# A change to a kernel

A Trainium2 kernel in Tile for eight cores. Each change is traced through the code before it is run; then its result is given, and at the end why.

## The reference

~~~python
import numpy as np
import jax
import jax.numpy as jnp
def _softmax(x, axis=-1):
    return jax.nn.softmax(x, axis=axis)
def _gelu(x):
    return jax.nn.gelu(x, approximate=True)
def _silu(x):
    return jax.nn.silu(x)
def _sigmoid(x):
    return jax.nn.sigmoid(x)
def _layernorm(x, axis=-1, eps=1e-05):
    m = jnp.mean(x, axis=axis, keepdims=True)
    v = jnp.var(x, axis=axis, keepdims=True)
    return (x - m) / jnp.sqrt(v + eps)
def _scatter_add(tgt, idx, src, axis=0):
    return tgt.at[idx].add(src)
def _segment_sum(src, seg, n):
    return jax.ops.segment_sum(src, seg, n)
kernel_name = 'mk_seq_postln_d1_jaxref_r4_e8e2b7'
def setup_float32(seed: int=0):
    np.random.seed(seed)
    _w = jnp.asarray
    def _L0_attn_setup():
        import jax, jax.numpy as jnp
        import numpy as np
        EMB = 256
        HEADS = 16
        HEADSIZE = EMB // HEADS
        EPS = 1e-05
        def _layernorm(x, g, b):
            m = jnp.mean(x, axis=-1, keepdims=True)
            v = jnp.mean((x - m) ** 2, axis=-1, keepdims=True)
            return (x - m) * jax.lax.rsqrt(v + EPS) * g + b
        key = jax.random.key(0)
        ks = jax.random.split(key, 6)
        B, T = (4, 512)
        s = 1.0 / np.sqrt(EMB)
        return {'x': jax.random.normal(ks[0], (B, T, EMB), dtype=jnp.float32), 'Wk': jax.random.normal(ks[1], (EMB, EMB), dtype=jnp.float32) * s, 'Wq': jax.random.normal(ks[2], (EMB, EMB), dtype=jnp.float32) * s, 'Wv': jax.random.normal(ks[3], (EMB, EMB), dtype=jnp.float32) * s, 'Wo': jax.random.normal(ks[4], (EMB, EMB), dtype=jnp.float32) * s, 'bo': jnp.zeros((EMB,), dtype=jnp.float32), 'kln_g': jnp.ones((HEADSIZE,), dtype=jnp.float32), 'kln_b': jnp.zeros((HEADSIZE,), dtype=jnp.float32), 'qln_g': jnp.ones((HEADSIZE,), dtype=jnp.float32), 'qln_b': jnp.zeros((HEADSIZE,), dtype=jnp.float32)}
    _L0_attn_in = _L0_attn_setup()
    def _L0_ffn_setup():
        import jax, jax.numpy as jnp
        import numpy as np
        B, T, D, E, FF, K = (4, 256, 256, 8, 512, 2)
        SINKHORN_ITERS = 3
        def _sinkhorn(log_alpha, iters=SINKHORN_ITERS):
            for _ in range(iters):
                log_alpha = log_alpha - jax.nn.logsumexp(log_alpha, axis=-1, keepdims=True)
                log_alpha = log_alpha - jax.nn.logsumexp(log_alpha, axis=-2, keepdims=True)
            gates = jnp.exp(log_alpha)
            return gates / (jnp.sum(gates, axis=-1, keepdims=True) + 1e-08)
        key = jax.random.key(0)
        ks = jax.random.split(key, 7)
        scale = 0.02
        return {'x': jax.random.normal(ks[0], (B, T, D), dtype=jnp.float32), 'router_w': jax.random.normal(ks[1], (E, D), dtype=jnp.float32) * scale, 'router_b': jnp.zeros((E,), dtype=jnp.float32), 'temperature': jnp.ones((1,), dtype=jnp.float32) * 0.5, 'wg': jax.random.normal(ks[2], (E, D, FF), dtype=jnp.float32) * scale, 'wp': jax.random.normal(ks[3], (E, D, FF), dtype=jnp.float32) * scale, 'wo': jax.random.normal(ks[4], (E, FF, D), dtype=jnp.float32) * scale}
    _L0_ffn_in = _L0_ffn_setup()
    _d = {'L0_attn_x': _L0_attn_in['x'], 'L0_attn_Wk': _L0_attn_in['Wk'], 'L0_attn_Wq': _L0_attn_in['Wq'], 'L0_attn_Wv': _L0_attn_in['Wv'], 'L0_attn_Wo': _L0_attn_in['Wo'], 'L0_attn_bo': _L0_attn_in['bo'], 'L0_attn_kln_g': _L0_attn_in['kln_g'], 'L0_attn_kln_b': _L0_attn_in['kln_b'], 'L0_attn_qln_g': _L0_attn_in['qln_g'], 'L0_attn_qln_b': _L0_attn_in['qln_b'], 'L0_ffn_router_w': _L0_ffn_in['router_w'], 'L0_ffn_router_b': _L0_ffn_in['router_b'], 'L0_ffn_temperature': _L0_ffn_in['temperature'], 'L0_ffn_wg': _L0_ffn_in['wg'], 'L0_ffn_wp': _L0_ffn_in['wp'], 'L0_ffn_wo': _L0_ffn_in['wo']}
    _x0 = _d['L0_attn_x']
    _d['L0_attn_x'] = jax.random.normal(jax.random.fold_in(jax.random.key(0), 1), (8, 512, 256), dtype=_x0.dtype)
    del _x0
    return _d
def reference_float32(L0_attn_x, L0_attn_Wk, L0_attn_Wq, L0_attn_Wv, L0_attn_Wo, L0_attn_bo, L0_attn_kln_g, L0_attn_kln_b, L0_attn_qln_g, L0_attn_qln_b, L0_ffn_router_w, L0_ffn_router_b, L0_ffn_temperature, L0_ffn_wg, L0_ffn_wp, L0_ffn_wo):
    def _L0_attn_ref(x, Wk, Wq, Wv, Wo, bo, kln_g, kln_b, qln_g, qln_b):
        import jax, jax.numpy as jnp
        import numpy as np
        EMB = 256
        HEADS = 16
        HEADSIZE = EMB // HEADS
        EPS = 1e-05
        def _layernorm(x, g, b):
            m = jnp.mean(x, axis=-1, keepdims=True)
            v = jnp.mean((x - m) ** 2, axis=-1, keepdims=True)
            return (x - m) * jax.lax.rsqrt(v + EPS) * g + b
        B, T, E = x.shape
        k = jnp.einsum('bte,fe->btf', x, Wk).reshape(B, T, HEADS, HEADSIZE)
        q = jnp.einsum('bte,fe->btf', x, Wq).reshape(B, T, HEADS, HEADSIZE)
        v = jnp.einsum('bte,fe->btf', x, Wv).reshape(B, T, HEADS, HEADSIZE)
        k = _layernorm(k, kln_g, kln_b)
        q = _layernorm(q, qln_g, qln_b)
        scale = E ** (-0.25)
        q = q * scale
        k = k * scale
        dot = jnp.einsum('bihd,bjhd->bhij', q, k)
        causal = jnp.triu(jnp.ones((T, T), dtype=bool), k=1)
        dot = jnp.where(causal, -jnp.inf, dot)
        att = jax.nn.softmax(dot, axis=-1)
        out = jnp.einsum('bhij,bjhd->bihd', att, v).reshape(B, T, E)
        return jnp.einsum('bte,fe->btf', out, Wo) + bo
    def _L0_ffn_ref(x, router_w, router_b, temperature, wg, wp, wo):
        import jax, jax.numpy as jnp
        import numpy as np
        B, T, D, E, FF, K = (4, 256, 256, 8, 512, 2)
        SINKHORN_ITERS = 3
        def _sinkhorn(log_alpha, iters=SINKHORN_ITERS):
            for _ in range(iters):
                log_alpha = log_alpha - jax.nn.logsumexp(log_alpha, axis=-1, keepdims=True)
                log_alpha = log_alpha - jax.nn.logsumexp(log_alpha, axis=-2, keepdims=True)
            gates = jnp.exp(log_alpha)
            return gates / (jnp.sum(gates, axis=-1, keepdims=True) + 1e-08)
        temp = jnp.maximum(temperature, 0.1)
        scores = (jnp.einsum('btd,ed->bte', x, router_w) + router_b) / temp
        gates = _sinkhorn(scores)
        topk_vals, topk_idx = jax.lax.top_k(gates, K)
        topk_gates = topk_vals / (jnp.sum(topk_vals, axis=-1, keepdims=True) + 1e-08)
        g = jax.nn.relu(jnp.einsum('btd,edf->btef', x, wg))
        p = jnp.einsum('btd,edf->btef', x, wp)
        all_out = jnp.einsum('btef,efd->bted', g * p, wo)
        gathered = jnp.take_along_axis(all_out, topk_idx[..., None], axis=2)
        expert_out = jnp.sum(gathered * topk_gates[..., None], axis=2)
        return x + expert_out
    x = L0_attn_x
    x = _layernorm(x + _L0_attn_ref(x, L0_attn_Wk, L0_attn_Wq, L0_attn_Wv, L0_attn_Wo, L0_attn_bo, L0_attn_kln_g, L0_attn_kln_b, L0_attn_qln_g, L0_attn_qln_b), axis=-1)
    x = _layernorm(x + _L0_ffn_ref(x, L0_ffn_router_w, L0_ffn_router_b, L0_ffn_temperature, L0_ffn_wg, L0_ffn_wp, L0_ffn_wo), axis=-1)
    return x
_drawn_inputs = setup_float32
def setup_float32(seed=0):
    import zlib
    import numpy as np
    out = dict(_drawn_inputs(seed))
    spreads = {'L0_attn_bo': (0.0, 0.1),
     'L0_attn_kln_g': (1.0, 0.6),
     'L0_attn_kln_b': (0.0, 0.8),
     'L0_attn_qln_g': (1.0, 0.6),
     'L0_attn_qln_b': (0.0, 0.8),
     'L0_ffn_router_b': (0.0, 0.8)}
    factors = {'L0_ffn_router_w': 5.449, 'L0_ffn_wg': 5.779, 'L0_ffn_wp': 4.774, 'L0_ffn_wo': 4.775}
    for name, (base, spread) in spreads.items():
        noise = np.random.default_rng([zlib.crc32(name.encode()), seed]).standard_normal(out[name].shape)
        drawn = base * np.exp(spread * noise) if base else spread * noise
        out[name] = jnp.asarray(drawn.astype(out[name].dtype))
    for name, factor in factors.items():
        out[name] = (out[name] * factor).astype(out[name].dtype)
    return out
def setup_inputs():
    return {k: jnp.asarray(v).astype(jnp.bfloat16) for k, v in setup_float32(0).items()}
def reference(**inputs):
    out = reference_float32(**{k: v.astype(jnp.float32) for k, v in inputs.items()})
    return jax.tree.map(lambda v: v.astype(jnp.bfloat16), out)
~~~

## The kernel

This version passes the check below. Parts that the changes do not touch are left out, as marked.

~~~python
import concourse.bass as bass
import concourse.tile as tile
from concourse import mybir
F32 = mybir.dt.float32
BF = mybir.dt.bfloat16
I32 = mybir.dt.int32
ALU = mybir.AluOpType
# ... lines 8 to 14 stand in the diff
def input_shard_spec():
    return {"L0_attn_x": (("core_a", "core_b", "hbm"), None, None)}
def kernel(tc, ins, outs):
    nc = tc.nc
    out = outs[0]
    x_d = ins["L0_attn_x"]
    with (
        tc.sbuf_pool(name="const", bufs=1) as cp,
        tc.sbuf_pool(name="wts", bufs=1) as wp_,
# ... lines 24 to 32 stand in the diff
            x_tok = ap_.tile([128, 4, 256], BF, name="x_tok")
            Wsb = {n: wp_.tile([128, 2, 256], BF, name=f"sb_{n}") for n in ("Wk", "Wq", "Wv", "Wo")}
            def load_w(eng, n):
                eng.dma_start(out=Wsb[n][:], in_=ins["L0_attn_" + n].rearrange("(b p) e -> p b e", p=128))
            p4 = cp.tile([16, 4], BF, name="p4")
            def load_p(eng, i):
                n = ("qln_g", "qln_b", "kln_g", "kln_b")[i]
                eng.dma_start(out=p4[:, i:i + 1], in_=ins["L0_attn_" + n].rearrange("(d o) -> d o", o=1))
# ... lines 41 to 52 left out
            bo_b = cp.tile([128, 256], BF, name="bo_b")
# ... lines 54 to 68 left out
            ident = cp.tile([128, 128], BF, name="ident")
# ... lines 70 to 72 left out
            nc.gpsimd.affine_select(out=ident[:], in_=ident[:], compare_op=ALU.not_equal, fill=1.0, base=0, pattern=[[-1, 128]], channel_multiplier=1)
            nc.gpsimd.affine_select(out=blk[:], in_=blk[:], compare_op=ALU.is_ge, fill=0.0, base=0, pattern=[[-16, 8], [0, 16]], channel_multiplier=1)
            nc.gpsimd.affine_select(out=blk[:], in_=blk[:], compare_op=ALU.is_ge, fill=0.0, base=15, pattern=[[16, 8], [0, 16]], channel_multiplier=-1)
            blk2 = blk[:].rearrange("p a b -> p (a b)")
            epsc = cp.tile([128, 1], F32, name="epsc")
            nc.vector.memset(epsc[:], EPS)
            mhalf = cp.tile([128, 1], F32, name="mhalf")
            nc.vector.memset(mhalf[:], -0.5)
            va = ap_.tile([128, 4, 16, 17], BF, name="va")
# ... lines 82 to 90 stand in the diff
            nc.vector.tensor_copy(r16[:], ident[0:16, 0:16].unsqueeze(1).to_broadcast([16, 8, 16]))
            identf = cp.tile([128, 128], F32, name="identf")
            nc.gpsimd.tensor_copy(identf[:], ident[:])
            aTs = ap_.tile([128, 2, 512], BF, name="aTs")
            nc.gpsimd.memset(aTs[:], 0.0)
            def bank(pool, tag, name, dt=F32):
                return pool.tile([128, 512 if dt == F32 else 1024], dt, name=name, tag=tag)
# ... lines 98 to 109 stand in the diff
            def wT_cen(n, pw):
                for k in range(2):
                    for fb in range(2):
                        nc.tensor.matmul(pw[:, k * 256 + fb * 128:k * 256 + fb * 128 + 128], lhsT=Wsb[n][:, fb, k * 128:(k + 1) * 128], rhs=cen[:], start=True, stop=True, skip_group_check=True)
# ... lines 114 to 120 stand in the diff
                cp_eng(WT[n][:].rearrange("p k f -> p (k f)"), pw)
            kT = [ap_.tile([128, 512], BF, name=f"kT{c}") for c in range(2)]
            qm = [ap_.tile([128, 4, 8, 128], BF, name=f"qm{c}") for c in range(2)]
            nt = {}
            def qk_mm(n, c, pq):
                for k in range(2):
                    nc.tensor.matmul(pq, lhsT=WT[n][:, k, c * 128:(c + 1) * 128], rhs=xT[:, k, :], start=(k == 0), stop=(k == 1))
                sq = wk.tile([128, 512], BF, name="sq")
                nc.scalar.activation(sq[:], pq, ACTF.Square)
                nt[n, c] = [pq, sq]
            def qk_var(n, c, pv):
                nc.tensor.matmul(pv, lhsT=blk2, rhs=nt[n, c][1][:], start=True, stop=True)
                rs = wk.tile([128, 512], F32, name="rs", bufs=2)
# ... lines 134 to 136 left out
            def qk_mul(n, c):
                pq, _, rs = nt[n, c]
# ... lines 139 to 147 left out
            def v_part(h, pv):
                for i in range(2):
                    b = 2 * h + i
                    for k in range(2):
                        nc.tensor.matmul(pv[:, i * 256:i * 256 + 256], lhsT=xT[:, k, b * 128:(b + 1) * 128], rhs=WT["Wv"][:, k, :], start=(k == 0), stop=(k == 1), skip_group_check=True)
                nc.scalar.copy(va[:, 2 * h:2 * h + 2, :, 0:16], pv.rearrange("p (b h d) -> p b h d", b=2, d=16))
# ... lines 154 to 175 left out
            wT_plain("Wo", nc.vector.tensor_copy)
# ... lines 177 to 180 left out
            k_fin(0)
            q_fin(0, (2, 3), nc.vector)
            qk_var("Wq", 1, bank(ps_m, "m", "vq1")[:])
            qk_var("Wk", 1, bank(ps_m, "m", "vk1")[:])
# ... lines 185 to 198 stand in the diff
            itemp = cp.tile([128, 1], F32, name="itemp")
            nitemp = cp.tile([128, 1], F32, name="nitemp")
            rbt = cp.tile([128, 8], F32, name="rbt")
            srw = cp.tile([128, 8], F32, name="srw")
            def router_setup():
                prw = ps_m.tile([128, 2, 8], BF, name="prw", tag="m")
# ... lines 205 to 211 stand in the diff
                nc.vector.tensor_copy(srw[:], psr[:])
                nc.vector.tensor_scalar(out=itemp[:], in0=tmp_b[:], scalar1=0.1, scalar2=None, op0=ALU.max)
                nc.vector.reciprocal(itemp[:], itemp[:])
# ... lines 215 to 221 stand in the diff
            nc.gpsimd.affine_select(out=triu[:], in_=onesb[:], compare_op=ALU.is_ge, fill=0.0, base=0, pattern=[[1, 128]], channel_multiplier=-1)
            iota = cp.tile([128, 128], BF, name="iota")
            pio = ps_m.tile([128, 128], F32, name="pio", tag="m")
            nc.tensor.matmul(pio[:], lhsT=onesb[:], rhs=triu[:], start=True, stop=True)
            nc.vector.tensor_copy(iota[:], pio[:])
            prs = cp.tile([1, 4, 16], F32, name="prs")
            nc.gpsimd.tensor_tensor(out=prs[:], in0=prow[:], in1=prow[:], op=ALU.mult)
            pm = cp.tile([1, 4], F32, name="pm")
            nc.vector.tensor_reduce(out=pm[:, 0:2], in_=prs[:, 0:2, :], axis=AX.X, op=ALU.max)
            nc.vector.tensor_reduce(out=pm[:, 2:4], in_=prs[:, 2:4, :], axis=AX.X, op=ALU.add)
            nc.vector.tensor_scalar(out=pm[:, 0:2], in0=pm[:, 0:2], scalar1=20.0, scalar2=None, op0=ALU.mult)
            nc.vector.scalar_tensor_tensor(out=pm[:, 0:2], in0=pm[:, 2:4], scalar=5.0, in1=pm[:, 0:2], op0=ALU.mult, op1=ALU.add)
# ... lines 234 to 240 stand in the diff
        cm = ap_.tile([8, 4], F32, name="cm")
        IBS = (1, 0, 2, 3)
        banks = [(ib, cg, j) for ib in IBS for cg in range(4) for j in range(ib, -1, -1)]
        Pt = {}
        def do_S(u):
            ib, cg, j = banks[u]
            c, hg = cg // 2, cg % 2
            st = bank(ps_s, "s", "st")
# ... lines 249 to 255 left out
        pob = {}
        def do_AV(ib, cg):
            if cg == 0:
                pob[ib] = bank(ps_o, "o", "pob")
            for a in range(4):
                h = 4 * cg + a
                for j in range(ib + 1):
                    nc.tensor.matmul(pob[ib][:, h * 17:h * 17 + 17], lhsT=Pt[ib, cg, j][:, a * 128:(a + 1) * 128], rhs=va[:, j, h, :], start=(j == 0), stop=(j == ib), skip_group_check=True)
        ch = {}
        def ch0(ib):
            pv = pob[ib][:, 0:272].rearrange("p (h d) -> p h d", d=17)
            rc = wk.tile([128, 16], F32, name="rc")
            nc.vector.reciprocal(rc[:], pv[:, :, 16])
            at = wk.tile([128, 16, 16], BF, name="at")
            nc.vector.tensor_tensor(out=at[:], in0=pv[:, :, 0:16], in1=rc[:].unsqueeze(2).to_broadcast([128, 16, 16]), op=ALU.mult)
# ... lines 271 to 321 stand in the diff
        def ch4(ib):
            cs = slice(ib * 128, ib * 128 + 128)
            ex = wk.tile([128, 8], F32, name="ex")
            es = wk.tile([128, 1], F32, name="es")
# ... lines 326 to 365 stand in the diff
            cmx = wk.tile([8, 1], F32, name="cmx")
# ... lines 367 to 403 stand in the diff
                for k in range(2):
                    nc.tensor.matmul(dst[:, f * n:(f + 1) * n], lhsT=w[e // 2][:, e % 2, k, f * 128:(f + 1) * 128], rhs=rhs(k), start=(k == 0), stop=(k == 1), skip_group_check=True)
        def dense(b, e, late):
            pool, tag = (ps_s, "s") if late else (ps_m, "m")
            xr = lambda k: x1T[:, k, b * 128:b * 128 + 128]
            pg = bank(pool, tag, "pg")
            ffn_mm(pg, wg, e, xr, 128)
            rg = wk.tile([128, 512], BF, name="rg")
            pp = bank(pool, tag, "pp")
            ffn_mm(pp, wpj, e, xr, 128)
            h = wk.tile([128, 512], BF, name="h")
            if late:
                nc.scalar.activation(rg[:], pg[:], ACTF.Relu)
                pb = wk.tile([128, 512], BF, name="pb")
                nc.scalar.copy(pb[:], pp[:])
                nc.gpsimd.tensor_tensor(out=h[:], in0=rg[:], in1=pb[:], op=ALU.mult)
# ... lines 420 to 426 stand in the diff
        def dense_store(b, e, late):
# ... lines 428 to 476 stand in the diff
            pc2 = wk.tile([1, 2, NS], F32, name="pc2")
            nc.vector.tensor_tensor(out=pc2[:], in0=cn[:, 0:4:2, DENSE:8], in1=cn[:, 1:4:2, DENSE:8], op=ALU.add)
            t = wk.tile([1, 4], F32, name="flt")
            nc.vector.tensor_reduce(out=t[:, 0:1], in_=pc2[:], axis=AX.XY, op=ALU.max)
            nc.vector.tensor_reduce(out=t[:, 1:2], in_=cn[:], axis=AX.XY, op=ALU.add)
            nc.vector.tensor_scalar(out=t[:, 0:1], in0=t[:, 0:1], scalar1=CAP + 0.5, scalar2=None, op0=ALU.is_ge)
# ... lines 483 to 485 left out
        def slow_attention():
            for ib in range(4):
                J = (ib + 1) * 128
                po = bank(ps_o, "o", "po_s")
                for h in range(16):
                    c, a = h // 8, h % 8
                    st = bank(ps_s, "s", "st_s")
                    nc.tensor.matmul(st[:, 0:J], lhsT=qm[c][:, ib, a, :], rhs=kT[c][:, 0:J], start=True, stop=True)
                    sf = wk.tile([128, 512], F32, name="sf", bufs=2)
                    nc.vector.tensor_copy(sf[:, 0:J], st[:, 0:J])
                    nc.gpsimd.affine_select(out=sf[:, J - 128:J], in_=sf[:, J - 128:J], compare_op=ALU.is_ge, fill=-3.0e38, base=0, pattern=[[-1, 128]], channel_multiplier=1)
                    nm = wk.tile([128, 2], F32, name="nm_s")
                    nc.vector.tensor_reduce(out=nm[:, 0:1], in_=sf[:, 0:J], axis=AX.X, op=ALU.max, negate=True)
                    pe = wk.tile([128, 512], BF, name="pe_s", bufs=2)
# ... lines 500 to 506 stand in the diff
                    nc.vector.tensor_copy(pT[:, 0:ib + 1], pt[:, 0:ib + 1])
                    for j in range(ib + 1):
# ... lines 509 to 515 stand in the diff
        def exact_mask():
            io8 = wk.tile([128, 8], F32, name="io8", bufs=1)
            nc.vector.tensor_scalar(out=io8[:], in0=iota[:, 0:8], scalar1=1.0, scalar2=None, op0=ALU.subtract)
# ... lines 519 to 525 stand in the diff
                nc.vector.tensor_tensor(out=m2[:, i], in0=io8[:].unsqueeze(1).to_broadcast([128, 4, 8]), in1=ixf[:, :, i:i + 1].to_broadcast([128, 4, 8]), op=ALU.is_equal)
            nc.vector.tensor_tensor(out=maskb[:], in0=m2[:, 0], in1=m2[:, 1], op=ALU.max)
        def general_path():
            slow_attention()
            for c in range(2):
# ... lines 531 to 550 stand in the diff
        nh = [0]
        ysp = [ap_.tile([128, NS, 256], BF, name=f"ysp{p}") for p in range(2)]
        def sparse_gp(p, e):
            xr = lambda k: xs[p][:, k, e, :]
            pg = bank(ps_s, "s", "sg")
            ffn_mm(pg, wg, DENSE + e, xr, CAP)
            pp = bank(ps_s, "s", "sp")
            ffn_mm(pp, wpj, DENSE + e, xr, CAP)
# ... lines 559 to 564 left out
        def sparse_down(p, e, h):
            py = bank(ps_o, "o", "sy")
            for f in range(4):
                nc.tensor.matmul(py[:, 0:256], lhsT=h[:, f, :], rhs=wo[(DENSE + e) // 2][:, e % 2, f, :], start=(f == 0), stop=(f == 3))
            nc.scalar.copy(ysp[p][:, e, :], py[:, 0:256])
        fin = [ap_.tile([128, 256], BF, name=f"fin{b}") for b in range(4)]
        every = [ap_.tile([128, 8, 256], BF, name=f"every{b}") for b in range(4)]
# ... lines 572 to 599 stand in the diff
        rv = nc.values_load(flag[0:1, 0:1], min_val=0, max_val=1, skip_runtime_bounds_check_because="the flag is the result of a comparison, 0 or 1")
        with tc.If(rv > 0):
            general_path()
# ... lines 603 to 610 stand in the diff
            for p in range(2):
                hh = [sparse_gp(p, 0)]
                for e in range(NS):
                    if e + 1 < NS:
                        hh.append(sparse_gp(p, e + 1))
                    sparse_down(p, e, hh[e])
                if p == 0:
                    for b, e in units[EARLY + LATE:]:
                        dense_store(b, e, False)
                for b in (2 * p, 2 * p + 1):
# ... lines 621 to 632 stand in the diff
~~~

## The check

Each version is built for the chip and then run in the instruction-level simulator with its race detector on. The run must end, and the outputs must be finite and agree with the reference within bounds. A version can fail by a data race, a semaphore race, a deadlock, NaN or inf, wrong values, a read of memory that it has not written, or a refusal by the build. The simulator fills memory that was never written with NaN and refuses most reads of bytes that still belong to an earlier tile. Tile gives a tile its slot at its first write; tiles of one tag take their slots in the order in which the code first writes them, while other ready work may be reordered; a deadlock over slots is found when the kernel is built.

## Change 1, to the kernel above

~~~diff
--- before.py
+++ after.py
@@ -8,7 +8,7 @@
 ACTF = mybir.ActivationFunctionType
 AX = mybir.AxisListType
 EPS = 1e-5
-EARLY, LATE = 8, 8
+EARLY, LATE = 4, 12
 DENSE = 4
 CAP = 112
 S_LIMIT2 = 76.0 ** 2
@@ -24,9 +24,8 @@
         tc.sbuf_pool(name="act", bufs=1) as ap_,
         tc.sbuf_pool(name="work", bufs=3) as wk,
         tc.psum_pool(name="ps_s", bufs=3) as ps_s,
-        tc.psum_pool(name="ps_a", bufs=1) as ps_a,
         tc.psum_pool(name="ps_m", bufs=2) as ps_m,
-        tc.psum_pool(name="ps_o", bufs=2) as ps_o,
+        tc.psum_pool(name="ps_o", bufs=3) as ps_o,
     ):
         with tc.manual_schedule(engines={mybir.EngineType.PE, mybir.EngineType.DVE, mybir.EngineType.Activation, mybir.EngineType.Pool}):
             nc.scalar.preload_act_table_set("natural_log_exp_and_others")
@@ -82,9 +81,6 @@
             nc.vector.memset(va[:, :, :, 16:17], 1.0)
             onesf = cp.tile([128, 128], F32, name="onesf")
             nc.vector.memset(onesf[:], 1.0)
-            e0 = cp.tile([128, 128], BF, name="e0")
-            nc.vector.memset(e0[:], 0.0)
-            nc.vector.memset(e0[0:1, :], 1.0)
             cen = cp.tile([128, 128], BF, name="cen")
             nc.vector.tensor_tensor(out=cen[:], in0=ident[:], in1=blk2, op=ALU.subtract)
             r16 = cp.tile([16, 8, 16], BF, name="r16")
@@ -98,12 +94,12 @@
             xT = ap_.tile([128, 2, 512], BF, name="xT")
             WT = {n: wp_.tile([128, 2, 256], BF, name=f"T_{n}") for n in Wsb}
             def warm_mm(n):
-                pwarm = ps_a.tile([128, 512], F32, name="pwarm", tag="a")
+                pwarm = ps_o.tile([128, 512], F32, name="pwarm", tag="o")
                 for _ in range(n):
                     nc.tensor.matmul(pwarm[:], lhsT=warm[:, 0:128], rhs=warm[:], start=True, stop=True, skip_group_check=True)
             warm_mm(5)
             def xT_part(k):
-                pt = ps_o.tile([128, 512], BF, name="pt", tag="o") if k else ps_a.tile([128, 512], BF, name="pt", tag="a")
+                pt = ps_o.tile([128, 512], BF, name="pt", tag="o") if k else ps_o.tile([128, 512], BF, name="pt", tag="o")
                 for b in range(4):
                     nc.tensor.transpose(pt[:, b * 128:(b + 1) * 128], x_tok[:, b, k * 128:(k + 1) * 128], ident[:])
                 (nc.scalar.copy if k else nc.vector.tensor_copy)(xT[:, k, :], pt[:])
@@ -114,7 +110,7 @@
                 nc.vector.tensor_copy(WT[n][:, 0, :], pw[:, 0:256])
                 nc.scalar.copy(WT[n][:, 1, :], pw[:, 256:512])
             def wT_plain(n, cp_eng):
-                pw = bank(ps_a, "a", "pwb")[:, 0:256].bitcast(BF)
+                pw = bank(ps_o, "o", "pwb")[:, 0:256].bitcast(BF)
                 for k in range(2):
                     for fb in range(2):
                         nc.tensor.transpose(pw[:, k * 256 + fb * 128:k * 256 + fb * 128 + 128], Wsb[n][:, fb, k * 128:(k + 1) * 128], ident[:])
@@ -185,14 +181,15 @@
             warm_mm(3)
             q_fin(0, (4, 5), nc.gpsimd)
             q_fin(0, (6, 7), nc.vector)
-            v_part(0, bank(ps_a, "a", "pv0")[:])
+            v_part(0, bank(ps_o, "o", "pv0")[:])
             qk_mul("Wq", 1)
             q_fin(1, (0, 1), nc.vector)
             qk_mul("Wk", 1)
             k_fin(1)
             q_fin(1, (5, 6, 7), nc.gpsimd)
             q_fin(1, (2, 3, 4), nc.vector)
-            rwT = cp.tile([128, 2, 8], F32, name="rwT")
+            wr = cp.tile([128, 2, 2, 8], BF, name="wr")
+            boT = cp.tile([128, 2, 128], BF, name="boT")
             rwTb = cp.tile([128, 2, 8], BF, name="rwTb")
             onesb = cp.tile([128, 128], BF, name="onesb")
             nc.gpsimd.memset(onesb[:], 1.0)
@@ -205,7 +202,17 @@
                 for k in range(2):
                     nc.tensor.transpose(prw[:, k, :], rwb[:, k * 128:(k + 1) * 128], ident[0:8, 0:8])
                 nc.vector.tensor_copy(rwTb[:], prw[:])
-                nc.vector.tensor_copy(rwT[:], rwTb[:])
+                pm = bank(ps_o, "o", "pwr")
+                for f in range(2):
+                    for k in range(2):
+                        nc.tensor.matmul(pm[:, f * 8:f * 8 + 8], lhsT=Wsb["Wo"][:, k, f * 128:(f + 1) * 128], rhs=rwTb[:, k, :], start=(k == 0), stop=(k == 1), skip_group_check=True)
+                pmv = pm[:, 0:16].rearrange("p (f e) -> p f e", f=2)
+                nc.vector.tensor_copy(wr[:, 0], pmv)
+                nc.vector.tensor_tensor(out=wr[:, 1], in0=pmv, in1=wr[:, 0], op=ALU.subtract)
+                pbo = ps_o.tile([128, 2, 128], BF, name="pbo", tag="o")
+                for k in range(2):
+                    nc.tensor.transpose(pbo[:, k, :], bo_b[:, k * 128:(k + 1) * 128], ident[:])
+                nc.vector.tensor_copy(boT[:], pbo[:])
                 psr = ps_m.tile([128, 8], F32, name="psr", tag="m")
                 for k in range(2):
                     nc.tensor.matmul(psr[:], lhsT=onesb[:], rhs=rwTb[:, k, :], start=(k == 0), stop=(k == 1))
@@ -215,7 +222,7 @@
                 nc.vector.tensor_scalar(out=nitemp[:], in0=itemp[:], scalar1=-1.0, scalar2=None, op0=ALU.mult)
                 nc.vector.tensor_scalar(out=rbt[:], in0=rb_b[:], scalar1=itemp[:], scalar2=None, op0=ALU.mult)
             def v_late():
-                v_part(1, bank(ps_a, "a", "pv1")[:])
+                v_part(1, bank(ps_o, "o", "pv1")[:])
             v_late()
             router_setup()
             triu = cp.tile([128, 128], BF, name="triu")
@@ -234,7 +241,11 @@
             nc.vector.tensor_tensor(out=pm[:, 2:3], in0=pm[:, 0:1], in1=pm[:, 1:2], op=ALU.mult)
             bad0 = cp.tile([1, 1], F32, name="bad0")
             nc.vector.tensor_scalar(out=bad0[:], in0=pm[:, 2:3], scalar1=S_LIMIT2 * 256, scalar2=None, op0=ALU.is_ge)
-        x1 = ap_.tile([128, 4, 256], F32, name="x1")
+        def rstd(mv):
+            rs = wk.tile([128, 1], F32, name="bnrs")
+            nc.scalar.activation(rs[:], mv[:, 1:2], ACTF.Ln, bias=epsc[:])
+            nc.scalar.activation(rs[:], rs[:], ACTF.Exp, scale=-0.5)
+            return rs
         x1b = ap_.tile([128, 4, 256], BF, name="x1b")
         x1T = ap_.tile([128, 2, 512], BF, name="x1T")
         la = ap_.tile([128, 4, 8], F32, name="la")
@@ -271,51 +282,41 @@
             ch[ib, "at"] = at
         def ch1(ib):
             cs = slice(ib * 128, ib * 128 + 128)
-            py = ps_a.tile([128, 512], F32, name="py", tag="a")
-            ch[ib, "py"] = py
-            nc.tensor.matmul(py[:, 0:256], lhsT=ident[:], rhs=x_tok[:, ib, :], start=True, stop=False, skip_group_check=True)
-            nc.tensor.matmul(py[:, 0:256], lhsT=ident[:], rhs=bo_b[:], start=False, stop=False, skip_group_check=True)
-            for k in range(2):
-                nc.tensor.matmul(py[:, 256 + k * 128:384 + k * 128], lhsT=ident[:], rhs=xT[:, k, cs], start=False, stop=False, skip_group_check=True)
-                nc.tensor.matmul(py[:, 256 + k * 128:384 + k * 128], lhsT=bo_b[:, k * 128:(k + 1) * 128], rhs=e0[:], start=False, stop=False, skip_group_check=True)
+            po = pob[ib]
+            nc.tensor.matmul(po[:, 0:256], lhsT=ident[:], rhs=x_tok[:, ib, :], start=True, stop=False, skip_group_check=True)
+            nc.tensor.matmul(po[:, 0:256], lhsT=ident[:], rhs=bo_b[:], start=False, stop=False, skip_group_check=True)
             atv = ch[ib, "at"][:].rearrange("p h d -> p (h d)")
-            pt = pob[ib][:, 0:128].bitcast(BF).rearrange("p (k t) -> p k t", k=2)
+            pt = po[:, 256:384].bitcast(BF).rearrange("p (k t) -> p k t", k=2)
             for k in range(2):
                 nc.tensor.transpose(pt[:, k], atv[:, k * 128:(k + 1) * 128], ident[:])
             aT = wk.tile([128, 2, 128], BF, name="aT")
             nc.vector.tensor_tensor(out=aT[:], in0=pt, in1=aTs[:, :, cs], op=ALU.add)
             ch[ib, "aT"] = aT
         def ch2(ib):
-            py, aT = ch[ib, "py"], ch[ib, "aT"]
-            for k in range(2):
-                for f in range(2):
-                    nc.tensor.matmul(py[:, 256 + k * 128:384 + k * 128], lhsT=WT["Wo"][:, f, k * 128:(k + 1) * 128], rhs=aT[:, f, :], start=False, stop=(f == 1), skip_group_check=True)
+            cs = slice(ib * 128, ib * 128 + 128)
+            po, aT = pob[ib], ch[ib, "aT"]
             for f in range(2):
-                nc.tensor.matmul(py[:, 0:256], lhsT=aT[:, f, :], rhs=WT["Wo"][:, f, :], start=False, stop=(f == 1), skip_group_check=True)
-            yT = wk.tile([128, 2, 128], F32, name="yT", bufs=2)
-            nc.scalar.copy(yT[:].rearrange("p k t -> p (k t)"), py[:, 256:512])
-            ch[ib, "yT"] = yT
+                nc.tensor.matmul(po[:, 0:256], lhsT=aT[:, f, :], rhs=WT["Wo"][:, f, :], start=False, stop=(f == 1), skip_group_check=True)
+            pr = po[:, 384:392]
+            parts = [(xT[:, k, cs], rwTb[:, k, :]) for k in range(2)] + [(boT[:, k, :], rwTb[:, k, :]) for k in range(2)]
+            parts += [(aT[:, f, :], wr[:, i, f, :]) for f in range(2) for i in range(2)]
+            for i, (l, r) in enumerate(parts):
+                nc.tensor.matmul(pr, lhsT=l, rhs=r, start=(i == 0), stop=(i == len(parts) - 1), skip_group_check=True)
             st = wk.tile([128, 6], F32, name="bnst")
-            nc.vector.bn_stats(out=st[:], in_=py[:, 0:256])
+            nc.vector.bn_stats(out=st[:], in_=po[:, 0:256])
             mv = wk.tile([128, 2], F32, name="bnmv")
             nc.vector.bn_aggr(out=mv[:], in_=st[:])
-            rs = wk.tile([128, 1], F32, name="bnrs")
-            nc.vector.tensor_tensor(out=rs[:], in0=mv[:, 1:2], in1=epsc[:], op=ALU.add)
-            nc.gpsimd.tensor_tensor(out=rs[:], in0=rs[:], in1=mhalf[:], op=ALU.pow)
-            ch[ib, "mv"], ch[ib, "rs"] = mv, rs
-        def ch3(ib):
-            mv, rs, yT = ch[ib, "mv"], ch[ib, "rs"], ch[ib, "yT"]
-            pr = pob[ib][:, 256:264]
-            for k in range(2):
-                nc.tensor.matmul(pr, lhsT=yT[:, k, :], rhs=rwT[:, k, :], start=(k == 0), stop=(k == 1), skip_group_check=True)
-            nc.vector.tensor_scalar(out=x1[:, ib, :], in0=ch[ib, "py"][:, 0:256], scalar1=mv[:, 0:1], scalar2=rs[:], op0=ALU.subtract, op1=ALU.mult)
-            nc.gpsimd.tensor_copy(x1b[:, ib, :], x1[:, ib, :])
             s0 = wk.tile([128, 8], F32, name="s0")
             nc.vector.scalar_tensor_tensor(out=s0[:], in0=srw[:], scalar=mv[:, 0:1], in1=pr, op0=ALU.mult, op1=ALU.subtract)
+            rs = rstd(mv)
+            ch[ib, "mv"], ch[ib, "rs"], ch[ib, "s0"] = mv, rs, s0
+        def ch3(ib):
+            mv, rs = ch[ib, "mv"], ch[ib, "rs"]
             nrs = wk.tile([128, 1], F32, name="nrs")
             nc.vector.tensor_tensor(out=nrs[:], in0=rs[:], in1=nitemp[:], op=ALU.mult)
+            nc.vector.tensor_scalar(out=x1b[:, ib, :], in0=pob[ib][:, 0:256], scalar1=mv[:, 0:1], scalar2=rs[:], op0=ALU.subtract, op1=ALU.mult)
             s1 = wk.tile([128, 8], F32, name="s1")
-            nc.vector.scalar_tensor_tensor(out=s1[:], in0=s0[:], scalar=nrs[:], in1=rbt[:], op0=ALU.mult, op1=ALU.add)
+            nc.vector.scalar_tensor_tensor(out=s1[:], in0=ch[ib, "s0"][:], scalar=nrs[:], in1=rbt[:], op0=ALU.mult, op1=ALU.add)
             mx = wk.tile([128, 1], F32, name="mx")
             nc.vector.tensor_reduce(out=mx[:], in_=s1[:], axis=AX.X, op=ALU.max, negate=True)
             ch[ib, "s1"], ch[ib, "mx"] = s1, mx
@@ -326,40 +327,38 @@
             nc.scalar.activation(ex[:], ch[ib, "s1"][:], ACTF.Exp, bias=ch[ib, "mx"][:], accum_out=es[:])
             nc.scalar.activation(es[:], es[:], ACTF.Ln)
             ch[ib, "es"] = es
-            pt = pob[ib][:, 0:128].bitcast(BF).rearrange("p (k t) -> p k t", k=2)
+            pt = pob[ib][:, 256:384].bitcast(BF).rearrange("p (k t) -> p k t", k=2)
             for k in range(2):
                 nc.tensor.transpose(pt[:, k], x1b[:, ib, k * 128:(k + 1) * 128], ident[:])
             nc.vector.tensor_copy(x1T[:, :, cs], pt)
         def ch5(ib):
             nc.vector.tensor_scalar(out=la[:, ib, :], in0=ch[ib, "s1"][:], scalar1=ch[ib, "mx"][:], scalar2=ch[ib, "es"][:], op0=ALU.add, op1=ALU.subtract)
         def ch6(ib):
-            pl = pob[ib][0:8, 128:256]
+            pl = pob[ib][0:8, 0:128]
             nc.tensor.transpose(pl, la[:, ib, :], identf[:])
             nc.vector.tensor_reduce(out=cm[:, ib:ib + 1], in_=pl, axis=AX.X, op=ALU.max)
         def run_attention():
             todo = {}
             n = len(banks)
-            CH = ((0, ch0), (2, ch1), (4, ch2), (7, ch3), (10, ch4), (11, ch5), (12, ch6))
-            start, freed = -9, [0, 0]
+            CH = ((0, ch0), (2, ch1), (4, ch2), (6, ch3), (8, ch4), (9, ch5), (10, ch6))
+            start, freed = -9, [0, 0, 0]
             for ib in IBS:
                 for cg in range(4):
-                    step = max(max(u for u in range(n) if banks[u][:2] == (ib, cg)) + 3, freed[-2])
+                    step = max(max(u for u in range(n) if banks[u][:2] == (ib, cg)) + 3, freed[-3])
                     todo.setdefault(step, []).append((do_AV, (ib, cg)))
-                start = max(step + 1, start + 6)
+                start = step + 1
                 for i, f in CH:
                     todo.setdefault(start + i, []).append((f, (ib,)))
-                freed.append(start + 13)
-            for u in range(start + 13):
+                freed.append(start + 11)
+            for u in range(start + 11):
                 if u < n:
                     do_S(u)
                 for f, a in todo.get(u, ()):
                     f(*a)
         A = ap_.tile([128, 4, 8], F32, name="A")
-        B = ap_.tile([128, 4, 8], F32, name="B")
-        G = ap_.tile([128, 4, 8], F32, name="G")
+        G = ap_.tile([128, 4, 8], BF, name="G")
         maskb = ap_.tile([128, 4, 8], BF, name="maskb")
         v8 = ap_.tile([128, 4, 8], F32, name="v8")
-        rden = ap_.tile([128, 4], F32, name="rden")
         def b48(ap):
             return ap.unsqueeze(2).to_broadcast([128, 4, 8])
         def sinkhorn():
@@ -367,37 +366,43 @@
             nc.vector.tensor_reduce(out=cmx[:], in_=cm[:], axis=AX.X, op=ALU.max)
             cmb = wk.tile([8, 128], F32, name="cmb")
             nc.vector.tensor_copy(cmb[:], cmx[:].to_broadcast([8, 128]))
-            pc = ps_a.tile([128, 8], F32, name="pc", tag="a")
+            pc = ps_o.tile([128, 8], F32, name="pc", tag="o")
             nc.tensor.matmul(pc[:], lhsT=cmb[:], rhs=identf[0:8, 0:8], start=True, stop=True)
             nc.vector.tensor_tensor(out=la[:], in0=la[:], in1=pc[:].unsqueeze(1).to_broadcast([128, 4, 8]), op=ALU.subtract)
             nc.scalar.activation(A[:], la[:], ACTF.Exp)
-            r, rs = None, None
             for it in range(3):
-                pcs = ps_a.tile([128, 8], F32, name="pcs", tag="a")
-                for b in range(4):
-                    lhsT = onesf[:] if it == 0 else r[:, b:b + 1].to_broadcast([128, 128])
-                    nc.tensor.matmul(pcs[:], lhsT=lhsT, rhs=A[:, b, :], start=(b == 0), stop=(b == 3))
+                if it > 0:
+                    rs = wk.tile([128, 4], F32, name="rsum")
+                    nc.vector.tensor_reduce(out=rs[:], in_=A[:], axis=AX.X, op=ALU.add)
+                    nc.vector.reciprocal(rs[:], rs[:])
+                    nc.vector.tensor_tensor(out=A[:], in0=A[:], in1=b48(rs[:]), op=ALU.mult)
+                pcs = ps_o.tile([128, 4, 8], F32, name="pcs", tag="o")
+                nc.tensor.matmul(pcs[:], lhsT=onesf[:], rhs=A[:], start=True, stop=True)
                 c = wk.tile([128, 8], F32, name="c")
-                nc.vector.reciprocal(c[:], pcs[:])
-                nc.vector.tensor_tensor(out=B[:], in0=A[:], in1=c[:].unsqueeze(1).to_broadcast([128, 4, 8]), op=ALU.mult)
-                if it < 2:
-                    rs = wk.tile([128, 4], F32, name="rsum")
-                    nc.vector.tensor_reduce(out=rs[:], in_=B[:], axis=AX.X, op=ALU.add)
-                    r = wk.tile([128, 4], F32, name="rrec")
-                    nc.vector.reciprocal(r[:], rs[:])
+                nc.vector.tensor_reduce(out=c[:], in_=pcs[:].rearrange("p b e -> p e b"), axis=AX.X, op=ALU.add)
+                nc.vector.reciprocal(c[:], c[:])
+                nc.vector.tensor_tensor(out=A[:], in0=A[:], in1=c[:].unsqueeze(1).to_broadcast([128, 4, 8]), op=ALU.mult)
             for b in range(4):
-                nc.vector.max(out=v8[:, b, :], in_=B[:, b, :])
-            nc.vector.tensor_tensor(out=maskb[:], in0=B[:], in1=v8[:, :, 1:2].to_broadcast([128, 4, 8]), op=ALU.is_ge)
-            return rs
-        def gates(rs):
+                nc.vector.max(out=v8[:, b, :], in_=A[:, b, :])
+            nc.vector.tensor_tensor(out=maskb[:], in0=A[:], in1=v8[:, :, 1:2].to_broadcast([128, 4, 8]), op=ALU.is_ge)
+        def gates():
             s3 = wk.tile([128, 4], F32, name="s3")
-            nc.vector.tensor_reduce(out=s3[:], in_=B[:], axis=AX.X, op=ALU.add)
-            nc.vector.scalar_tensor_tensor(out=s3[:], in0=rs[:], scalar=1e-8, in1=s3[:], op0=ALU.mult, op1=ALU.add)
+            nc.vector.tensor_reduce(out=s3[:], in_=A[:], axis=AX.X, op=ALU.add)
+            nc.vector.tensor_scalar(out=s3[:], in0=s3[:], scalar1=1e-8, scalar2=1e-8, op0=ALU.add, op1=ALU.mult)
+            rden = wk.tile([128, 4], F32, name="rden")
             nc.vector.tensor_tensor(out=rden[:], in0=v8[:, :, 0], in1=v8[:, :, 1], op=ALU.add)
-            nc.vector.scalar_tensor_tensor(out=rden[:], in0=s3[:], scalar=1e-8, in1=rden[:], op0=ALU.mult, op1=ALU.add)
+            nc.vector.tensor_tensor(out=rden[:], in0=rden[:], in1=s3[:], op=ALU.add)
+            gt = wk.tile([128, 4, 8], F32, name="gt")
             nc.vector.reciprocal(rden[:], rden[:])
-            nc.vector.tensor_tensor(out=G[:], in0=B[:], in1=b48(rden[:]), op=ALU.mult)
-            nc.vector.tensor_tensor(out=G[:], in0=G[:], in1=maskb[:], op=ALU.mult)
+            nc.vector.tensor_tensor(out=gt[:], in0=A[:], in1=b48(rden[:]), op=ALU.mult)
+            nc.vector.tensor_tensor(out=G[:], in0=gt[:], in1=maskb[:], op=ALU.mult)
+        def layernorm(y, dst):
+            st = wk.tile([128, 6], F32, name="bnst")
+            nc.vector.bn_stats(out=st[:], in_=y[:])
+            mv = wk.tile([128, 2], F32, name="bnmv")
+            nc.vector.bn_aggr(out=mv[:], in_=st[:])
+            rs = rstd(mv)
+            nc.vector.tensor_scalar(out=dst, in0=y[:], scalar1=mv[:, 0:1], scalar2=rs[:], op0=ALU.subtract, op1=ALU.mult)
         ysb = ap_.tile([128, 4, DENSE, 256], BF, name="ysb")
         def ffn_mm(dst, w, e, rhs, n):
             for f in range(4):
@@ -420,7 +425,7 @@
             else:
                 nc.vector.tensor_scalar(out=rg[:], in0=pg[:], scalar1=0.0, scalar2=None, op0=ALU.max)
                 nc.vector.tensor_tensor(out=h[:], in0=rg[:], in1=pp[:], op=ALU.mult)
-            py = bank(pool, tag, "pyd")
+            py = bank(ps_m, "m", "pyd")
             for f in range(4):
                 nc.tensor.matmul(py[:, 0:256], lhsT=h[:, f * 128:(f + 1) * 128], rhs=wo[e // 2][:, e % 2, f, :], start=(f == 0), stop=(f == 3))
             return py[:, 0:256]
@@ -428,49 +433,42 @@
             py = dense(b, e, late)
             (nc.scalar.copy if late else nc.vector.tensor_copy)(ysb[:, b, e, :], py)
         NS = 8 - DENSE
-        pos = ap_.tile([128, 4, NS], F32, name="pos")
+        pos = ap_.tile([128, 4, NS], BF, name="pos")
         oneh = [ap_.tile([128, 2, NS, 128], BF, name=f"oneh{p}") for p in range(2)]
         gath = [ap_.tile([128, 2, NS, 128], BF, name=f"gath{p}") for p in range(2)]
         comb = [ap_.tile([128, 2, NS, 128], BF, name=f"comb{p}") for p in range(2)]
-        diag = [ap_.tile([128, DENSE, 128], BF, name=f"diag{b}") for b in range(4)]
+        diag = [ap_.tile([128, 2, DENSE, 128], BF, name=f"diag{p}") for p in range(2)]
         xs = [ap_.tile([128, 2, NS, CAP], BF, name=f"xs{p}") for p in range(2)]
         flag = cp.tile([1, 1], I32, name="flag")
         def route():
             m = maskb[:, :, DENSE:8]
-            pp = ps_a.tile([128, 4, NS], F32, name="ppos", tag="a")
+            pp = ps_o.tile([128, 4, NS], F32, name="ppos", tag="o")
             nc.tensor.matmul(pp[:], lhsT=triu[:], rhs=m, start=True, stop=False, skip_group_check=True)
             for p in range(2):
                 nc.tensor.matmul(pp[:, 2 * p + 1, :], lhsT=onesb[:], rhs=maskb[:, 2 * p, DENSE:8], start=False, stop=True, skip_group_check=True)
             nc.vector.tensor_tensor(out=pos[:], in0=pp[:], in1=m, op=ALU.mult)
+        def spread(t):
+            return t.unsqueeze(3).to_broadcast([128, 2, t.shape[2], 128])
         def one_hot(p):
-            for i in range(2):
-                for e in range(NS):
-                    nc.vector.tensor_scalar(out=oneh[p][:, i, e, :], in0=iota[:], scalar1=pos[:, 2 * p + i, e:e + 1], scalar2=None, op0=ALU.is_equal)
+            nc.vector.tensor_tensor(out=oneh[p][:], in0=iota[:].unsqueeze(1).unsqueeze(1).to_broadcast([128, 2, NS, 128]), in1=spread(pos[:, 2 * p:2 * p + 2, :]), op=ALU.is_equal)
         def gather(p):
             for k in range(2):
                 px = bank(ps_s, "s", "pxs")
                 for i in range(2):
                     nc.tensor.matmul(px[:, 0:NS * CAP], lhsT=x1b[:, 2 * p + i, k * 128:(k + 1) * 128], rhs=oneh[p][:, i, :, 0:CAP], start=(i == 0), stop=(i == 1))
                 (nc.vector.tensor_copy if k else nc.scalar.copy)(xs[p][:, k].rearrange("p e s -> p (e s)"), px[:, 0:NS * CAP])
-        def gated(p, eng):
-            for i in range(2):
-                for e in range(NS):
-                    g = G[:, 2 * p + i, DENSE + e:DENSE + e + 1]
-                    if eng is nc.vector:
-                        eng.tensor_scalar(out=gath[p][:, i, e, :], in0=iota[:], scalar1=pos[:, 2 * p + i, e:e + 1], scalar2=g, op0=ALU.is_equal, op1=ALU.mult)
-                    else:
-                        eng.tensor_scalar(out=gath[p][:, i, e, :], in0=oneh[p][:, i, e, :], scalar1=g, scalar2=None, op0=ALU.mult)
+        def gated(p):
+            nc.vector.tensor_tensor(out=gath[p][:], in0=oneh[p][:], in1=spread(G[:, 2 * p:2 * p + 2, DENSE:8]), op=ALU.mult)
         def comb_t(p):
             for i in range(2):
                 pt = ps_o.tile([128, NS, 128], BF, name="pcomb", tag="o")
                 for e in range(NS):
                     nc.tensor.transpose(pt[:, e, :], gath[p][:, i, e, :], ident[:])
                 (nc.vector.tensor_copy if i else nc.scalar.copy)(comb[p][:, i], pt[:])
-        def diag_b(b, eng):
-            for e in range(DENSE):
-                eng.tensor_scalar(out=diag[b][:, e, :], in0=ident[:], scalar1=G[:, b, e:e + 1], scalar2=None, op0=ALU.mult)
+        def diag_p(p):
+            nc.vector.tensor_tensor(out=diag[p][:], in0=ident[:].unsqueeze(1).unsqueeze(1).to_broadcast([128, 2, DENSE, 128]), in1=spread(G[:, 2 * p:2 * p + 2, 0:DENSE]), op=ALU.mult)
         def make_flag():
-            pn = ps_a.tile([128, 4, 8], F32, name="pn", tag="a")
+            pn = ps_o.tile([128, 4, 8], F32, name="pn", tag="o")
             nc.tensor.matmul(pn[:], lhsT=onesb[:], rhs=maskb[:], start=True, stop=True)
             cn = wk.tile([1, 4, 8], F32, name="cn")
             nc.vector.tensor_copy(cn[:], pn[0:1])
@@ -500,7 +498,7 @@
                     nc.scalar.activation(pe[:, 0:J], sf[:, 0:J], ACTF.Exp, bias=nm[:, 0:1], accum_out=nm[:, 1:2])
                     nc.vector.reciprocal(nm[:, 1:2], nm[:, 1:2])
                     nc.vector.tensor_scalar(out=pe[:, 0:J], in0=pe[:, 0:J], scalar1=nm[:, 1:2], scalar2=None, op0=ALU.mult)
-                    pt = ps_a.tile([128, 4, 128], BF, name="pt_s", tag="a")
+                    pt = ps_o.tile([128, 4, 128], BF, name="pt_s", tag="o")
                     for j in range(ib + 1):
                         nc.tensor.transpose(pt[:, j, :], pe[:, j * 128:(j + 1) * 128], ident[:])
                     pT = wk.tile([128, 4, 128], BF, name="pT_s", bufs=2)
@@ -509,7 +507,7 @@
                         nc.tensor.matmul(po[:, h * 16:h * 16 + 16], lhsT=pT[:, j, :], rhs=va[:, j, h, 0:16], start=(j == 0), stop=(j == ib), skip_group_check=True)
                 at = wk.tile([128, 256], BF, name="at_s", bufs=1)
                 nc.vector.tensor_copy(at[:], po[:, 0:256])
-                pt = ps_a.tile([128, 4, 128], BF, name="pt_s", tag="a")
+                pt = ps_o.tile([128, 4, 128], BF, name="pt_s", tag="o")
                 for k in range(2):
                     nc.tensor.transpose(pt[:, k, :], at[:, k * 128:(k + 1) * 128], ident[:])
                 nc.vector.tensor_copy(aTs[:, :, ib * 128:(ib + 1) * 128], pt[:, 0:2])
@@ -519,7 +517,7 @@
             ix = wk.tile([128, 8], mybir.dt.uint32, name="ix", bufs=2)
             ixf = wk.tile([128, 4, 8], F32, name="ixf", bufs=1)
             for b in range(4):
-                nc.vector.max_index(out=ix[:], in_max=v8[:, b, :], in_values=B[:, b, :])
+                nc.vector.max_index(out=ix[:], in_max=v8[:, b, :], in_values=A[:, b, :])
                 nc.vector.tensor_copy(ixf[:, b, :], ix[:])
             m2 = wk.tile([128, 2, 4, 8], F32, name="m2", bufs=1)
             for i in range(2):
@@ -531,20 +529,23 @@
                 nc.vector.memset(kT[c][:], 0.0)
             nc.vector.memset(va[:, :, :, 0:16], 0.0)
             run_attention()
-            rs = sinkhorn()
+            sinkhorn()
             exact_mask()
-            gates(rs)
-            nc.vector.tensor_scalar(out=G[:], in0=G[:], scalar1=0.5, scalar2=None, op0=ALU.mult)
+            gates()
+            gh = wk.tile([128, 4, 8], F32, name="gh", bufs=1)
+            nc.vector.tensor_scalar(out=gh[:], in0=G[:], scalar1=0.5, scalar2=None, op0=ALU.mult)
             for b in range(4):
+                xa = wk.tile([128, 256], F32, name="xa", bufs=2)
+                nc.vector.tensor_copy(xa[:], x1b[:, b, :])
                 for e in range(8):
                     py = dense(b, e, False)
-                    nc.vector.scalar_tensor_tensor(out=x1[:, b, :], in0=py, scalar=G[:, b, e:e + 1], in1=x1[:, b, :], op0=ALU.mult, op1=ALU.add)
+                    nc.vector.scalar_tensor_tensor(out=xa[:], in0=py, scalar=gh[:, b, e:e + 1], in1=xa[:], op0=ALU.mult, op1=ALU.add)
+                nc.vector.tensor_copy(x1b[:, b, :], xa[:])
             nc.vector.memset(ysb[:], 0.0)
             for p in range(2):
                 nc.vector.memset(xs[p][:], 0.0)
                 nc.vector.memset(comb[p][:], 0.0)
-            for b in range(4):
-                nc.vector.memset(diag[b][:], 0.0)
+                nc.vector.memset(diag[p][:], 0.0)
         hz = [ap_.tile([128, 4, 128], BF, name=f"hz{i}") for i in range(3)]
         for t in hz:
             nc.gpsimd.memset(t[:, :, CAP:128], 0.0)
@@ -572,28 +573,26 @@
         def acc_dense(b):
             acc = bank(ps_m, "m", "acc")
             for e in range(DENSE):
-                nc.tensor.matmul(acc[:, 0:256], lhsT=diag[b][:, e, :], rhs=ysb[:, b, e, :], start=(e == 0), stop=False)
+                nc.tensor.matmul(acc[:, 0:256], lhsT=diag[b // 2][:, b % 2, e, :], rhs=ysb[:, b, e, :], start=(e == 0), stop=False)
             return acc
         def acc_sparse(b, acc, es):
             for e in es:
                 nc.tensor.matmul(acc[:, 0:256], lhsT=comb[b // 2][:, b % 2, e, :], rhs=ysp[b // 2][:, e, :], start=False, stop=(e == NS - 1))
         run_attention()
-        rs = sinkhorn()
+        sinkhorn()
         route()
         one_hot(0)
         gather(0)
         one_hot(1)
         gather(1)
-        gates(rs)
+        gates()
         make_flag()
-        gated(0, nc.vector)
+        gated(0)
         comb_t(0)
-        diag_b(0, nc.vector)
-        diag_b(1, nc.vector)
-        gated(1, nc.gpsimd)
+        diag_p(0)
+        gated(1)
         comb_t(1)
-        diag_b(2, nc.gpsimd)
-        diag_b(3, nc.gpsimd)
+        diag_p(1)
         units = [(b, e) for b in IBS for e in range(DENSE)]
         for i, (b, e) in enumerate(units[:EARLY + LATE]):
             dense_store(b, e, i >= EARLY)
@@ -603,8 +602,8 @@
         with tc.collective(replica_groups=[list(range(8))], shared_outs=[t[:] for t in every], sems=4) as cc:
             def finish_block(b, acc):
                 y = wk.tile([128, 256], F32, name="y2")
-                nc.vector.scalar_tensor_tensor(out=y[:], in0=x1[:, b, :], scalar=2.0, in1=acc[:, 0:256], op0=ALU.mult, op1=ALU.add)
-                layernorm(nc, wk, y, fin[b][:], epsc, mhalf)
+                nc.vector.scalar_tensor_tensor(out=y[:], in0=x1b[:, b, :], scalar=2.0, in1=acc[:, 0:256], op0=ALU.mult, op1=ALU.add)
+                layernorm(y, fin[b][:])
                 cc.remote_dma_broadcast_einops(every[b][:], fin[b][:], remote_sem=cc.sems[b], repeat="R p f -> S p R f")
                 cc.wait_inc(cc.sems[b], 16, acquire=[every[b][:]])
                 nc.sync.dma_start(out=out[:, b * 128:(b + 1) * 128, :].rearrange("r p e -> p r e"), in_=every[b][:])
@@ -621,12 +620,3 @@
                     acc = acc_dense(b)
                     acc_sparse(b, acc, range(NS))
                     finish_block(b, acc)
-def layernorm(nc, wk, y, dst, epsc, mhalf):
-    st = wk.tile([128, 6], F32, name="bnst")
-    nc.vector.bn_stats(out=st[:], in_=y[:])
-    mv = wk.tile([128, 2], F32, name="bnmv")
-    nc.vector.bn_aggr(out=mv[:], in_=st[:])
-    rs = wk.tile([128, 1], F32, name="bnrs")
-    nc.vector.tensor_tensor(out=rs[:], in0=mv[:, 1:2], in1=epsc[:], op=ALU.add)
-    nc.gpsimd.tensor_tensor(out=rs[:], in0=rs[:], in1=mhalf[:], op=ALU.pow)
-    nc.vector.tensor_scalar(out=dst, in0=y[:], scalar1=mv[:, 0:1], scalar2=rs[:], op0=ALU.subtract, op1=ALU.mult)
~~~

### Trace

1. The hunks, in order.
- `EARLY, LATE = 4, 12` changes the split of the dense units.
- Pool `ps_a` goes, and `ps_o` becomes `bufs=3`.
- `e0` goes. `warm_mm`, `xT_part(0)`, `wT_plain`, `pv0` and `pv1` move to tag "o".
- `rwT` goes. `wr` [128,2,2,8] and `boT` [128,2,128] arrive, filled in `router_setup` through `pwr` and `pbo` on tag "o".
- `x1` (F32) goes, and `rstd` (Ln, then Exp) arrives.
- `ch1` to `ch4` and `ch6` put residual, transposes, router logits and column transposes into regions of one bank, `pob[ib]`. The steps of `CH` and `freed` change.
- `sinkhorn` normalises `A` in place, `G` and `pos` become BF, and `gates` is recomputed.
- `dense` takes `pyd` from `ps_m`. `one_hot`, `gated` and `diag_p` become single broadcast products.
- `slow_attention`, `exact_mask`, `general_path`, `acc_dense`, `finish_block` and `layernorm` follow the renames.

2. Do the banks fit? Before: 3+1+2+2 = 8. After: 3+2+3 = 8. At one bank per tile this matches the 8 banks. SBUF loses `x1`, `B`, `e0` and `rwT` and gains less than that, so no sum is needed.

3. Units: 4 times DENSE=4 gives 16 pairs. `units[:EARLY + LATE]` is all 16 in both versions, so `units[EARLY + LATE:]` stays empty and every `ysb` block is written.

4. Slots of tag "o" in attention. `banks` has 8, 4, 12 and 16 entries for ib 1, 0, 2, 3, so n=40.
- ib=1: last u are 1,3,5,7; steps 4,6,8,10; start 11; `ch6` at 21; freed 22.
- ib=0: last u are 8 to 11; steps 11 to 14; start 15; freed 26.
- ib=2: last u are 14,17,20,23; steps 17,20,23,26; start 27; freed 38.
- ib=3: `freed[-3]` is 22; last u are 27,31,35,39; steps 30,34,38,42; start 43; `ch6` at 53; freed 54.

The loop runs u = 0 to 53 and so reaches the last `ch6`. The fourth `pob` is first written at step 30, after step 21 has emitted the last use of the first. No cycle over slots shows here.

5. `router_setup`. `Wsb["Wo"][:, k, f*128:...]` has output features on partitions and input features f as columns; with `rwTb[:, k, :]` the sum over k is Wo^T times rw^T for input block f. That matches `aT[:, f, :]` later. `wr[:, 0]` is the BF rounding and `wr[:, 1]` the remainder. Each VectorE instruction there has at most one PSUM input. The two f groups follow one another, so the second `start` clears bits that the first no longer needs. `boT[:, k, t]` holds bo of channel k*128+p for all t, because `bo_b` is used as a row broadcast. All are written before attention reads them.

6. The accumulation in `ch1` and `ch2`, for ib=1. `ch0` reads `pob[1][:, 0:272]`, after which the bank may be reused. `ch1` issues, in order:
- `matmul(po[:, 0:256], ..., rhs=x_tok[:, ib, :], start=True, stop=False)`: clears the bank's bits in all four quadrants and sets those of columns 0 to 255.
- `rhs=bo_b[:], start=False`: adds bo; bits stay set.
- `pt = po[:, 256:384].bitcast(BF)`, then `nc.tensor.transpose(pt[:, k], ...)` for k=0,1, with BF output.

`ch2` then issues `matmul(po[:, 0:256], lhsT=aT[:, f, :], ..., start=False)` for f=0,1, meant to add to x + bo.

Does the open group survive the transposes? `po[:, 256:384]` is bytes 1024 to 1535 of the 2 KiB row that holds columns 0 to 255, so the bank is the same. The Trainium skill's PSUM page states that a PE transpose of 2-byte elements clears the bank's bits as `first_mm` does, whatever its own flag. Its partitions are all 128, so every quadrant is cleared. The data x + bo stays in columns 0 to 255 with its bits clear.

So f=0 overwrites columns 0 to 255 with its own product, and f=1 adds to that. The bank then holds only attention times Wo; x and bo are lost.

7. Could another order save it? The transposes read `at` and the x matmul must follow the reads that make `at`; the code places the transposes after the two matmuls. `ch2` needs `aT`, which reads `pt`, so the transposes always precede `ch2`. Only transposes ahead of the x matmul would help, and no line asks for that. In the text before, the open group was in `py` from `ps_a` and the transposes in `pob[ib]`, which are separate banks.

Is bank-wide clearing effective in the check? The passing code wrote `py[:, 256 + k * 128:...]` with `start=False` after a start on `py[:, 0:256]` only, in a slot with earlier users. It got correct values because that start cleared the rest of the bank too.

8. Size of the effect. `bn_stats` takes mean and variance of `po[:, 0:256]` without the residual. `x1b` becomes the normalised attention projection instead of that of x plus it. `pr` still includes x and bo through `xT` and `boT`, so the logits are scaled with a mean and `rs` that do not belong to them, and routing shifts as well. x has unit spread, so this is far above rounding. Nothing here is NaN: `rstd` takes Ln of variance plus EPS.

9. The `pr` group in `ch2`: its `start=(i == 0)` clears the bank, but the group on columns 0 to 255 has ended. Eight parts, i=0 to 7, add into columns 384 to 391. It closes with the order of those lines. `ch4` and `ch6` transpose into regions whose groups are over.

10. `sinkhorn`: trip 0 divides by column sums; trips 1 and 2 first divide by row sums. The first row step is already in `la`. `pcs[:].rearrange("p b e -> p e b")` reduced over b gives 8 sums in F32. `gates`: the denominator is v0+v1+1e-8*(s3+1e-8), which matches the reference algebra.

11. `pos` in BF: counts up to 256 are exact, and those up to CAP compare correctly with `iota`. The broadcast products write [128,2,4,128] from SBUF operands on VectorE. `gh` keeps an F32 scalar for `general_path`. `layernorm` and `rstd` are defined before `finish_block`. The left-out lines are not relied upon.

12. Weighing: slots, shapes and algebra close. The finding of step 6 holds for every block in the written order and needs no timing: the residual and bias vanish from the attention sum. The forecast is finite but wrong values; the remaining doubt is whether the simulator's transpose clears the bits as stated.

Verdict before the run: it gives wrong values (chance of passing: 17 in 100).

### Result

The version gave wrong values.

~~~text
AssertionError: relative error 1.380151e+00 > 2e-2
assert 1.3801506706261648 < 0.02
~~~

## Trying a fix

Step 6 found it: the BF transposes of `ch1` clear the bank's bits under x + bo, so `ch2` overwrites that sum; hence 1.380151e+00 against 2e-2. The open group must start after them. Starting it in `ch2`, behind the VectorE read of `pt`, fixes that order.

~~~diff
--- before.py
+++ after.py
@@ -284,6 +284,4 @@
             cs = slice(ib * 128, ib * 128 + 128)
             po = pob[ib]
-            nc.tensor.matmul(po[:, 0:256], lhsT=ident[:], rhs=x_tok[:, ib, :], start=True, stop=False, skip_group_check=True)
-            nc.tensor.matmul(po[:, 0:256], lhsT=ident[:], rhs=bo_b[:], start=False, stop=False, skip_group_check=True)
             atv = ch[ib, "at"][:].rearrange("p h d -> p (h d)")
             pt = po[:, 256:384].bitcast(BF).rearrange("p (k t) -> p k t", k=2)
@@ -296,4 +294,6 @@
             cs = slice(ib * 128, ib * 128 + 128)
             po, aT = pob[ib], ch[ib, "aT"]
+            nc.tensor.matmul(po[:, 0:256], lhsT=ident[:], rhs=x_tok[:, ib, :], start=True, stop=False, skip_group_check=True)
+            nc.tensor.matmul(po[:, 0:256], lhsT=ident[:], rhs=bo_b[:], start=False, stop=False, skip_group_check=True)
             for f in range(2):
                 nc.tensor.matmul(po[:, 0:256], lhsT=aT[:, f, :], rhs=WT["Wo"][:, f, :], start=False, stop=(f == 1), skip_group_check=True)
~~~

The four matmuls on columns 0 to 255 now follow one another, with no transpose between, and `pr` starts only after them. Columns 256 to 383 are read into `aT` before the new start. No tile or bank is added. A later fault in the BF gates, the logits or the final residual could have been hidden, but their algebra closes, so passing is likely. Chance of passing: 84 in 100.

The patched version passed the check.

The pass, with only the x and bo matmuls moved, confirms the cause and cures the fault; the patched version was not run on a chip. Those matmuls now wait for the read of `pt` into `aT`, so they can no longer run before it. The change's layout of one bank per block is kept. Placing them in `ch1` after the transposes would also put the start behind the clearing. The pass does not show that `general_path` ran.

## Why change 1 failed

The rule that decides is from the Trainium skill's PSUM page: a PE transpose of 2-byte elements clears the bank's `has_written` bits as `first_mm` does, and the next matmul without `first_mm` overwrites there. Before the change the open group lay in `py` from `ps_a` and the transposes in `pob[ib]`, another bank. A chip would be harmed: the page gives the clearing as measured on trn2.

The trace in hindsight. Step 6 decided it, and step 7 ruled out an order that would save the sum. Recounted: bytes 1024 to 1535, n=40, frees at 22, 26, 38 and 54, and 8 parts in `pr` all hold. Step 1 is loose in two places: it calls `one_hot`, an `is_equal` comparison, a product, and it says that `general_path`, `layernorm` and `finish_block` follow the renames, though `general_path` also gains `xa` and `gh`, `layernorm` now takes its factor from `rstd` (Ln, then Exp) where it used `ALU.pow` before, and `finish_block` reads the BF `x1b` in place of the F32 `x1`.

The doubt left in step 12, whether the simulator's transpose clears the bits, is settled: with only those two matmuls moved, the patched version passes. The algebra of steps 5 and 10 and the BF counts of step 11, unchanged by the repair, pass with it. Step 5 read the row broadcast of `bo_b` from its use; the lines that fill it are left out. The branch of `general_path` is not shown to have run.

To carry over. When a change moves a transpose of 1- or 2-byte elements into a PSUM bank, check that no accumulation group is open in that bank in the quadrants that the transpose writes, even in other columns: on trn2 the transpose clears that bank's bits in the quadrants it writes, and the group's next matmul overwrites its sum.
